# A change to a kernel

A Trainium2 kernel in raw Bass. Each change is traced through the code before it is run; then its result is given, and at the end why.

## The inputs

The reference program's inputs, by name, type and shape:

~~~text
L0_attn_x: float32 [16, 512, 128]
L0_attn_qkv_w: float32 [128, 128]
L0_attn_temp: float32 [16, 1]
L0_attn_out_w: float32 [128, 128]
L0_attn_out_b: float32 [128]
L0_ffn_W1: float32 [4, 128, 512]
L0_ffn_b1: float32 [4, 512]
L0_ffn_W2: float32 [4, 512, 128]
L0_ffn_b2: float32 [4, 128]
L0_ffn_Wg: float32 [128, 4]
L0_ffn_bg: float32 [4]
L1_attn_w_qkv: float32 [128, 384]
L1_attn_w_proj: float32 [128, 128]
L1_attn_b_proj: float32 [128]
L1_ffn_expert_sel: float32 [32, 128]
L1_ffn_keys: float32 [32, 128, 64]
L1_ffn_values: float32 [32, 64, 128]
~~~

## The kernel

This version passes the check below. Parts that the changes do not touch are left out, as marked.

~~~python
from contextlib import ExitStack
import numpy as np
import concourse.bass as bass
from concourse import mybir
ALU = mybir.AluOpType
ACT = mybir.ActivationFunctionType
AXX = mybir.AxisListType.X
F32 = mybir.dt.float32
F32R = mybir.dt.float32r
BF16 = mybir.dt.bfloat16
FP16 = mybir.dt.float16
P = 128
D = 128
BATCH, SEQ = 16, 512
BLK = SEQ // P
TILES = BATCH
PAIRS = TILES // 2
HEADS, HD = 16, 8
E0, FF0 = 4, 512
# ... lines 20 to 28 left out
GROUPS, HPG = 4, 4
VC = 3 * HD + 1
# ... lines 31 to 38 left out
def token_constants():
# ... lines 40 to 46 left out
    for part in range(3):
# ... lines 48 to 50 left out
    small = np.zeros((P, 64), np.float32)
    small[0:4, 0] = small[4:8, 1] = small[8:12, 2] = 1
    small[0, 3] = small[1, 4] = small[2, 5] = 1
# ... lines 54 to 85 left out
def macaron(nc, x_in, w, const, out):
    whole = ExitStack()
    with whole:
        def sem(name):
            return whole.enter_context(nc.semaphore(name))
        def persistent(name, shape, dt=F32):
            return whole.enter_context(nc.sbuf_tensor(name, shape, dt))
        ps = whole.enter_context(nc.psum_tensor("ps", [P, 8, 512], F32))
        x = persistent("x", [P, TILES * BLK, D])
        ident = persistent("ident", [P, P])
        ident_b = persistent("ident_b", [P, P], BF16)
        small = persistent("small", [P, 64])
# ... lines 98 to 101 left out
        router1 = persistent("router1", [P, E1])
# ... lines 103 to 110 left out
        def early_sb(name, shape, dt=F32):
            return early.enter_context(nc.sbuf_tensor(name, shape, dt))
        stage = [early_sb(f"stage{b}", [P, 2048]) for b in range(2)]
        w1_hl = early_sb("w1_hl", [P, 2, E0, FF0], F32R)
        w2_hl = early_sb("w2_hl", [P, 2, FB0, E0 * D], F32R)
        sel_expert = early_sb("sel_expert", [P, E0, P], BF16)
        gate_w = early_sb("gate_w", [P, E0])
        gate_b = early_sb("gate_b", [P, E0])
        bias_m = early_sb("bias_m", [P, 2, 512], BF16)
        ones3 = early_sb("ones3", [P, P], BF16)
# ... lines 121 to 127 left out
        qkv_f = early_sb("qkv_f", [P, 2, P])
        qkvT_hl = early_sb("qkvT_hl", [P, 2, P], F32R)
        out_b0 = early_sb("out_b0", [P, D])
        temp_b = early_sb("temp_b", [P, HEADS])
        temp_ind = early_sb("temp_ind", [P, HEADS])
        head_rows = early_sb("head_rows", [P, P])
        with ExitStack() as once_own:
            bias_f = once_own.enter_context(nc.sbuf_tensor("bias_f", [P, 2, 512], F32))
            bias_p = once_own.enter_context(nc.sbuf_tensor("bias_p", [P, 3, 2, 512], BF16))
            bias_r = once_own.enter_context(nc.sbuf_tensor("bias_r", [P, 2, 2, 512], F32))
        ffn0_own = ExitStack()
        def ffn0_sb(name, shape, dt=F32):
            return ffn0_own.enter_context(nc.sbuf_tensor(name, shape, dt))
# ... lines 141 to 146 left out
        def att0_sb(name, shape, dt=F32):
            return att0_own.enter_context(nc.sbuf_tensor(name, shape, dt))
# ... lines 149 to 165 left out
        def ffn1_memory():
            with ExitStack() as own:
                def sb(name, shape, dt=F32):
                    return own.enter_context(nc.sbuf_tensor(name, shape, dt))
# ... lines 170 to 181 left out
        def late_sb(name, shape, dt=F32):
            return late.enter_context(nc.sbuf_tensor(name, shape, dt))
        w_qk = late_sb("w_qk", [P, 4, 2, P], F32R)
        w_v = late_sb("w_v", [P, P])
        w_o = late_sb("w_o", [P, P])
        out_b1 = late_sb("out_b1", [P, D])
        stack_sel = late_sb("stack_sel", [P, GROUPS, 4, P], F32R)
# ... lines 189 to 192 left out
        ident_r = late_sb("ident_r", [P, P], F32R)
        k_pad = late_sb("k_pad", [P, HEADS, SEQ], F32R)
# ... lines 195 to 197 left out
        shift = late_sb("shift", [P, 2, BLK, P], F32R)
        with ExitStack() as once_own:
            stage_l = [once_own.enter_context(nc.sbuf_tensor(f"stage_l{b}", [P, 2048], F32)) for b in range(2)]
# ... lines 201 to 204 left out
        v_parts = [late_sb(f"v_parts{b}", [P, BLK, HEADS, VC], BF16) for b in range(2)]
        o_sum = late_sb("o_sum", [P, HPG * BLK, HD])
        o_rcp = late_sb("o_rcp", [P, HPG * BLK])
        o_all = late_sb("o_all", [P, BLK, D])
        oT = late_sb("oT", [P, SEQ])
# ... lines 210 to 215 stand in the diff
        def sig(ph, name):
            ph = KIND[ph]
            if (ph, name) not in signals:
                signals[ph, name] = sem(f"{name}_{ph}")
            return signals[ph, name]
        class Chain:
# ... lines 222 to 226 left out
            def step(self, ins):
                self.n += 1
                return ins.then_inc(self.s, 1)
            def settle(self):
                self.eng.wait_ge(self.s, self.t * self.per + self.n)
# ... lines 232 to 234 left out
        def pass_wait(eng, s, value):
            if eng not in passed:
                passed[eng] = sem(f"passed{len(passed)}")
            eng.wait_ge(s, value)
            eng.sem_inc(passed[eng], 1)
# ... lines 240 to 269 left out
        PASS1, PASS2, OB, MISC = 0, 2, 6, 7
# ... lines 271 to 278 left out
        views = w
        staged = [(v, n) for v, n in views["staged"]]
        @block.sync
# ... lines 282 to 309 stand in the diff
                    (out_b1[:], views["out_b1"].partition_broadcast(P)),
                    (cos_t[:], const["cos"]), (sin_t[:], const["sin"])]):
                sp.dma_start(dst, src).then_inc(sig(4, "tables"), 16)
            for n, (v, cols) in enumerate(views["staged_late"]):
                m = n + len(staged)
                sp.dma_start(stage_l[n][:, 0:cols], v).then_inc(w_in, 16)
                sp.wait_ge(w_in, 16 * (m + 1))
            ov = out.rearrange("t (p b) d -> p t b d", p=P)
            with sp.Fori(0, TILES) as t:
                sp.wait_ge(sig(5, "x_done"), (t + TILES) * 4 + 4)
                sp.dma_start(ov[:, bass.ds(t, 1)], xs[:, bass.ds(t, 1)]).then_inc(stored, 16)
            sp.wait_ge(stored, 16 * TILES)
        @block.gpsimd
        def _(pool):
            pool.memset(neg_half[:], -0.5)
            pool.memset(ones3[:], 0.0)
            pool.memset(bias_f[:], 0.0).then_inc(setup, 1)
            for b in range(2):
                last = pool.memset(onehotT[b][:], 0.0)
            last.then_inc(setup, 1)
            def rstd_of(ph):
                def head(t, p):
                    ve = sig(ph, "var_eps")
                    pass_wait(pool, sig(ph, "meanvar"), t + 1)
                    pool.tensor_scalar(var_eps[:], meanvar[:, :, 1], LN_EPS, None, ALU.add).then_inc(ve, 1)
# ... lines 335 to 338 left out
                def step(t, fb, more):
                    if fb == LEAD and more:
                        rstd_of(ph)(t + 1, 0)
                    if fb in POOL_FB:
                        pool.wait_ge(sig(ph, "hi"), t * FB1 + fb + 1)
                        s = fb % RING1
                        pool.tensor_tensor(m["lo"][:, s], m["m32"][:, s], m["hi"][:, s].bitcast(F32),
                                           ALU.subtract).then_inc(sig(ph, "lo_pool"), 1)
# ... lines 347 to 356 left out
            for ph in range(3):
                if ph == 1:
                    for b in range(2):
                        last = pool.memset(pi[b][:], 0.0)
                    last.then_inc(sig(1, "zeroed"), 1)
                with pool.Fori(FIRST[ph], FIRST[ph] + TILES) as t:
                    rstd_of(ph)(t, 0)
                    if ph == 1:
                        pool.wait_ge(sig(1, "xn"), t + 1)
                        xt = x[:, bass.ds(t * BLK, BLK), :]
                        pool.tensor_tensor(xt, xt, out_b0[:].unsqueeze(1).broadcast_to([P, BLK, D]),
                                           ALU.add).then_inc(sig(1, "biased"), 1)
                barrier(pool, ph + 1)
            for ph in (3, 4, 5):
                if ph in FFN1_PH:
                    m = ffn1_mem
                    for b in range(2):
                        last = pool.memset(m["gateT"][b][:], 0.0)
# ... lines 375 to 384 stand in the diff
                        pool.tensor_tensor(xt, xt, out_b1[:].unsqueeze(1).broadcast_to([P, BLK, D]),
                                           ALU.add).then_inc(sig(4, "biased"), 1)
                    def x_low(t, p):
# ... lines 388 to 390 left out
                    def rope_sum(t, a):
# ... lines 392 to 394 left out
                        pool.tensor_tensor(rope[:, 2], rope[:, 0], rope[:, 1],
                                           ALU.add).then_inc(sig(4, "rope_sum"), 1)
# ... lines 397 to 400 left out
                    def value_rest(t, p, i):
                        pool.wait_ge(sig(4, "v_part"), t * 2 + i + 1)
                        parts = v_parts[p][:, :, :, HD * i:HD * i + HD]
# ... lines 404 to 407 left out
                    def step4(t, p, h, more):
# ... lines 409 to 415 left out
                        pool.wait_ge(sig(4, "prob"), t * 2 * HEADS + 2 * h + 2)
# ... lines 417 to 421 left out
                        if h in (7, 8) and more:
                            rope_low(n, q, h - 7)
                        if h in (9, 12) and more:
# ... lines 425 to 435 stand in the diff
                            step4(t, p, h, True)
                    def body4(t, p, more):
                        for h in range(EARLY, HEADS):
# ... lines 439 to 445 left out
        def _(act):
            def copy(o, i):
                return act.activation(o, i, ACT.Copy)
            def transposed(ph, t, p):
                act.wait_ge(sig(ph, "tr"), t + 1)
                copy(xnT[:], wide(TR)).then_inc(sig(ph, "xnT"), 1)
                copy(xnT_hl[p][:, 0, :], wide(TR)).then_inc(sig(ph, "x_hi"), 1)
            def ffn0(ph):
                def hot(t, p):
                    act.wait_ge(sig(ph, "hotT"), t + 1)
                    src = wide(SM, dt=BF16)[0:3 * E0, 512:1024]
                    copy(onehotT[p][0:3 * E0, :], src).then_inc(sig(ph, "onehotT"), 1)
                def head(t, p):
                    transposed(ph, t, p)
                    if ph == 0:
                        act.wait_ge(setup, 2)
                    hot(t, p)
                def body(t, p, more):
                    for fb in range(FB0):
# ... lines 465 to 467 left out
                        copy(g_hi[:, fb, :], g32[:, fb, :]).then_inc(sig(ph, "g_hi"), 1)
# ... lines 469 to 473 left out
            def ffn1(ph):
# ... lines 475 to 482 left out
                def high(t, fb):
                    act.wait_ge(sig(ph, "m"), t * FB1 + fb + 1)
                    copy(m["hi"][:, fb % RING1], m["m32"][:, fb % RING1]).then_inc(sig(ph, "hi"), 1)
                def y_out(t):
                    act.wait_ge(sig(ph, "y"), t + 1)
                    copy(m["yT"][:], wide(Y1)).then_inc(sig(ph, "yT"), 1)
                def step(t, p, fb, more, before=None):
                    act.wait_ge(sig(ph, "h"), t * FB1 + fb + 1)
                    act.activation(m["relu"][:, fb % 4, :], wide(h1_bank[fb]), ACT.Relu)\
                       .then_inc(sig(ph, "relu"), 1)
                    if fb > 0:
                        high(t, fb - 1)
                    elif before is not None:
                        high(before, FB1 - 1)
                    if more and fb == 8:
                        transposed(ph, t + 1, 1 - p)
                    if more and fb == 10:
                        sigmoid(t + 1, 1 - p)
                    if more and fb == 15:
                        gateT(t + 1, 1 - p)
                def head(t, p):
                    transposed(ph, t, p)
                    sigmoid(t, p)
                    act.wait_ge(sig(ph, "zeroed"), 1 + FIRST[ph] // TILES)
# ... lines 507 to 521 left out
            def attention0():
                ph = 1
                def step(t, k, here):
                    if here(0):
                        act.wait_ge(sig(ph, "piT"), t + 1)
                        copy(piT[:], wide(PT)).then_inc(sig(ph, "piT_sb"), 1)
                    if here(1):
                        act.wait_ge(sig(ph, "s_shift"), t + 2)
                        act.activation(sexp[:], sexp[:], ACT.Exp).then_inc(sig(ph, "s_exp"), 1)
                    if here(2):
                        transposed(ph, t + 2, k % 2)
                    if here(0):
                        act.wait_ge(sig(ph, "pi_rows"), t + 1)
                        act.activation(pi_rows[:], wide(PR), ACT.Copy, accum_out=pi_sum[:])\
                           .then_inc(sig(ph, "pi_sum"), 1)
                    if here(2):
                        act.wait_ge(sig(ph, "w"), t + 3)
                        a = (k + 2) % 4
                        act.activation(wsq[a][:], wide(WT), ACT.Square, accum_out=norm2[:])\
                           .then_inc(sig(ph, "wsq"), 1)
                        copy(w32[a][:], wide(WT)).then_inc(sig(ph, "w32"), 1)
                three_deep(act, step)
            def attention1():
                ph = 4
                one_row = small[:, 10:11]
                def queries(t, g, dst, name):
                    act.wait_ge(sig(ph, name), t * GROUPS + g + 1)
                    copy(dst, wide(MISC)).then_inc(sig(ph, name + "_sb"), 1)
                def key_pads(t, g):
# ... lines 551 to 555 left out
                    last.then_inc(sig(ph, "k_pad"), 1)
                def head_a(t, p):
                    act.wait_ge(sig(ph, "tr"), t + 1)
                    copy(xnT[:], wide(MISC)).then_inc(sig(ph, "xnT"), 1)
                    copy(xnT_hl[p][:, 0, :], wide(MISC)).then_inc(sig(ph, "x_hi"), 1)
                def head_b(t, p):
                    act.wait_ge(sig(ph, "v"), t + 1)
                    copy(v32[:], rows4(MISC)).then_inc(sig(ph, "v32"), 1)
                    part(t, p, 0)
                def part(t, p, i):
# ... lines 566 to 570 left out
                    copy(v_parts[p][:, :, :, HD * i:HD * i + HD], src[:].rearrange("p b (h d) -> p b h d", d=HD))\
                        .then_inc(sig(ph, "v_part" if i < 2 else "v_parts"), 1)
                def rope_high(t, p, a):
                    act.wait_ge(sig(ph, "rope_sum"), t * 2 + a + 1)
                    copy(qk_hl[p][:, a, 0], rope[:, 2]).then_inc(sig(ph, "qk_hi"), 1)
                def exps(t, h):
                    s = h % HP
                    for half in range(2):
                        act.wait_ge(sig(ph, "st"), t * 2 * HEADS + 2 * h + half + 1)
# ... lines 580 to 582 left out
                def project(t):
                    act.wait_ge(sig(ph, "oT"), t + 1)
                    copy(oT[:], wide(MISC)).then_inc(sig(ph, "oT_sb"), 1)
# ... lines 586 to 624 left out
                def head(t, p):
# ... lines 626 to 631 left out
                    act.wait_ge(sig(ph, "zeroed"), 1)
# ... lines 633 to 661 left out
        def _(dve):
            def copy(o, i):
                return dve.tensor_copy(o, i)
            def sub(o, a, b):
                return dve.tensor_tensor(o, a, b, ALU.subtract)
            once = Chain(dve, sem("dve_once"), 0)
# ... lines 668 to 674 stand in the diff
                    last = once.step(sub(pieces[1], src, pieces[0].bitcast(F32)))
                once.settle()
                dve.sem_inc(stage_free, 1)
            def flat(ap):
                dims = "abcd"[:len(ap.shape) - 1]
                return ap if len(ap.shape) == 2 else ap.rearrange(f"p {' '.join(dims)} -> p ({' '.join(dims)})")
# ... lines 681 to 684 left out
            def normalise(ph, t, part):
                if part == 0:
# ... lines 687 to 695 left out
                else:
                    dve.wait_ge(sig(ph, "rstd"), t + 1)
                    for b in range(BLK):
                        last = dve.tensor_scalar(xn[:, b, :], x_block(ph, t, b),
                                                 meanvar[:, b, 0:1], rstd[:, b:b + 1],
                                                 ALU.subtract, ALU.mult)
                    last.then_inc(sig(ph, "xn"), 1)
# ... lines 703 to 740 stand in the diff
                def route(t, p):
                    rc.tile(t)
                    dve.wait_ge(sig(ph, "lg"), t + 1)
                    lg = ps[:, SM, 0:BLK * E0].rearrange("p (b e) -> p b e", e=E0)
                    bc = [P, BLK, E0]
                    rc.step(dve.tensor_tensor(logit[:], lg, gate_b[:].unsqueeze(1).broadcast_to(bc), ALU.add))
                    rc.settle()
                    rc.step(dve.tensor_reduce(best[:], logit[:], AXX, ALU.max))
                    rc.settle()
                    rc.step(dve.tensor_tensor(equal[:], logit[:], best[:].unsqueeze(2).broadcast_to(bc),
                                              ALU.is_equal))
                    rc.settle()
                    rc.step(dve.tensor_tensor(equal[:], equal[:], small[:, 6:10].unsqueeze(1).broadcast_to(bc),
                                              ALU.mult))
                    rc.settle()
                    rc.step(dve.tensor_reduce(first[:], equal[:], AXX, ALU.max))
                    rc.settle()
                    rc.step(dve.tensor_tensor(logit[:], equal[:], first[:].unsqueeze(2).broadcast_to(bc),
                                              ALU.is_equal))
                    rc.settle()
                    rc.step(dve.tensor_scalar(half_hot[p][:], logit[:], 0.5, None, ALU.mult))
# ... lines 762 to 765 left out
                    dve.sem_inc(sig(ph, "hot"), 1)
                def masked(t, p, e):
                    dve.wait_ge(sig(ph, "mask"), t * E0 + e + 1)
                    dve.tensor_tensor(x_masked[p][:, e], xnT_hl[p][:].bitcast(F32),
                                      wide(MASK + e % 2).unsqueeze(1).broadcast_to([P, 2, SEQ]),
                                      ALU.mult).then_inc(sig(ph, "x_masked"), 1)
                def g_low(t, fb):
                    dve.wait_ge(sig(ph, "g_hi"), t * FB0 + fb + 1)
                    sub(g_lo[:, fb], g32[:, fb], g_hi[:, fb].bitcast(F32)).then_inc(sig(ph, "g_lo"), 1)
                def add_y(t, p, tb):
                    dve.wait_ge(sig(ph, "y"), t * BLK + tb + 1)
                    xt = x_block(ph, t, tb)
                    for e in range(E0):
                        last = dve.scalar_tensor_tensor(
                            out=xt, in0=ps[:, Y0 + tb % 2, e * D:e * D + D].unsqueeze(1),
                            scalar=half_hot[p][:, tb, e:e + 1],
                            in1=xt, op0=ALU.mult, op1=ALU.add)
                        ac.step(last)
                        ac.settle()
                    dve.sem_inc(sig(ph, "x_done"), 1)
                def head(t, p):
                    if ph == 0:
# ... lines 788 to 797 stand in the diff
                    if more:
                        if ph == 0 and p == 1:
                            dve.wait_ge(x_rest, 16)
# ... lines 801 to 816 left out
            def ffn1(ph):
                m = ffn1_mem
                rc = Chain(dve, sig(ph, "route_steps"), 11)
                def top(t, stage):
                    if stage == 0:
# ... lines 822 to 825 left out
                        dve.sem_inc(sig(ph, "logit"), 1)
# ... lines 827 to 843 left out
                    if stage == 3:
# ... lines 845 to 847 left out
                        dve.sem_inc(sig(ph, "gates"), 1)
# ... lines 849 to 861 left out
                def add_y(t):
                    dve.wait_ge(sig(ph, "y_rows"), t + 1)
                    dve.scalar_tensor_tensor(out=x_tile(ph, t), in0=rows4(TR), scalar=0.5, in1=x_tile(ph, t),
                                             op0=ALU.mult, op1=ALU.add).then_inc(sig(ph, "x_done"), 4)
                def step(t, p, fb, more, before=None):
                    dve.wait_ge(sig(ph, "relu"), t * FB1 + fb + 1)
                    dve.tensor_tensor(m["m32"][:, fb % RING1], m["relu"][:, fb % 4], wide(G1 + fb % 2),
                                      ALU.mult).then_inc(sig(ph, "m"), 1)
                    if fb > 0:
                        low(t, fb - 1)
                    elif before is not None:
                        low(before, FB1 - 1)
                    if more and fb in (LEAD, LEAD + 1):
                        normalise(ph, t + 1, fb - LEAD)
                    if more and fb == 9:
                        x_low(ph, t + 1, 1 - p)
                    if more and fb in (10, 11, 12, 13):
                        top(t + 1, fb - 10)
# ... lines 880 to 897 left out
            def attention0():
# ... lines 899 to 901 left out
                def scaled(t):
# ... lines 903 to 911 left out
                    dve.sem_inc(sig(ph, "norm_ind"), 1)
# ... lines 913 to 920 left out
                def softmax(t, p):
# ... lines 922 to 929 left out
                    dve.sem_inc(sig(ph, "pi"), 1)
# ... lines 931 to 946 left out
                def attended(t, k):
                    dve.wait_ge(sig(ph, "w32"), t + 1)
                    dve.scalar_tensor_tensor(out=outT[:], in0=w32[k][:], scalar=dots[:, 0:1], in1=pi_rows[:],
                                             op0=ALU.mult, op1=ALU.mult).then_inc(sig(ph, "outT"), 1)
                def add_y(t):
                    dve.wait_ge(sig(ph, "biased"), t + 1)
                    dve.wait_ge(sig(ph, "y"), t + 1)
                    dve.tensor_tensor(x_tile(ph, t), x_tile(ph, t), rows4(YA), ALU.add)\
                       .then_inc(sig(ph, "x_done"), 4)
                def step(t, k, here):
                    if here(1):
                        scaled(t + 1)
                    if here(2):
                        normalise(ph, t + 2, 1)
                    if here(1):
                        shifted(t + 1)
                    if here(-1):
                        add_y(t - 1)
                    if here(1):
                        softmax(t + 1, (k + 1) % 2)
                    if here(2):
                        x_low(ph, t + 2, k % 2)
                    if here(0):
                        minus_attn(t, k)
                    if here(3):
                        normalise(ph, t + 3, 0)
                    if here(0):
# ... lines 974 to 979 stand in the diff
                    dve.wait_ge(sig(ph, "qk"), t * 4 + i + 1)
                    if i == 2:
                        dve.wait_ge(sig(ph, "rope_sum"), t * 2 + 1)
                    dve.tensor_tensor(rope[:, i % 2], wide(MISC), (cos_t, sin_t)[i % 2][:],
                                      ALU.mult).then_inc(sig(ph, "qk_read"), 1)
# ... lines 985 to 989 left out
                def minus_max(t, g):
                    dve.wait_ge(sig(ph, "qmax"), (t * GROUPS + g + 1) * 16)
                    to = shift[:, g % 2].rearrange("p b (j r) -> p b j r", r=32)[:, :, :, 3 * HD]
                    dve.tensor_scalar(to, qmax[:, g % 2].rearrange("p j b -> p b j"), -1.0, None,
                                      ALU.mult).then_inc(sig(ph, "shift"), 1)
                def low(t, h):
                    dve.wait_ge(sig(ph, "prob"), t * 2 * HEADS + 2 * h + 1)
                    s, kb = h % HP, slice(0, BLK - POOL_KB)
                    sub(prob_lo[:, s, kb], prob[:, s, kb], prob_hi(s)[:, kb]).then_inc(sig(ph, "lo_dve"), 1)
                def output(t, g):
                    dve.wait_ge(sig(ph, "pv"), (t * GROUPS + g + 1) * HPG)
                    o = ps[:, OB, 0:HPG * BLK * VC].rearrange("p (n c) -> p n c", c=VC)
                    dve.tensor_reduce(o_sum[:], o[:, :, 0:3 * HD].rearrange("p n (k d) -> p n d k", k=3),
                                      AXX, ALU.add)
# ... lines 1004 to 1008 left out
                    last = dve.tensor_tensor(to, src, rcp.unsqueeze(3).broadcast_to([P, HPG, BLK, HD]), ALU.mult)
                    if g == GROUPS - 1:
                        last.then_inc(sig(ph, "o_all"), 1)
# ... lines 1012 to 1017 stand in the diff
                        maxima(t, h // HPG, h % HPG)
                        if h == HPG - 1:
                            minus_max(t, 0)
                    for h in range(EARLY):
                        step(t, p, h, True)
                def add_projected(t):
                    dve.wait_ge(sig(ph, "y"), t + 1)
                    dve.wait_ge(sig(ph, "biased"), t + 1)
                    dve.tensor_tensor(x_tile(ph, t), x_tile(ph, t), rows4(MISC), ALU.add)\
                       .then_inc(sig(ph, "x_done"), 4)
                def step(t, p, h, more, before=None):
                    n = t + 1
                    if h == 1 and more:
# ... lines 1031 to 1041 stand in the diff
                        low(before, HEADS - 1)
                    if h == 6 and more:
                        rotary(n, 1)
                    if ahead < HEADS or more:
                        maxima(t + ahead // HEADS, ahead % HEADS // HPG, ahead % HPG, (2, 3))
                    if h % HPG == 0 and h > 0:
                        output(t, h // HPG - 1)
                    if h == 0 and before is not None:
                        output(before, GROUPS - 1)
                    if h == 2 and before is not None:
                        add_projected(before)
                    if ahead % HPG == HPG - 1 and (ahead < HEADS or more):
                        minus_max(t + ahead // HEADS, ahead % HEADS // HPG)
                def body(t, p, more):
                    for h in range(EARLY, HEADS):
# ... lines 1057 to 1059 left out
                            step(t + 1, 1 - p, h, two_more(t), before=t)
                    else:
                        low(t, HEADS - 1)
                        output(t, GROUPS - 1)
# ... lines 1064 to 1069 stand in the diff
            barrier(dve, 1)
            dve.wait_ge(sig(1, "zeroed"), 1)
            attention0()
            barrier(dve, 2)
            ffn0(2)
# ... lines 1075 to 1090 stand in the diff
            barrier(dve, 6)
        @block.tensor
        def _(pe):
            def three(dst, w_hi, w_lo, x_hi, x_lo, start=True, stop=True):
# ... lines 1095 to 1097 left out
            def transpose_in(ph, t, bank):
                pe.wait_ge(sig(ph, "xn"), t + 1)
                for b in range(BLK):
                    last = pe.transpose(rows4(bank)[:, b], xn[:, b], ident[:])
                last.then_inc(sig(ph, "tr"), 1)
            def route(ph, t, weights, n):
                pe.wait_ge(sig(ph, "xnT"), t + 1)
                for b in range(BLK):
                    dst = ps[:, SM, b * E0:b * E0 + E0] if n == E0 else rows4(SM)[:, b, 0:n]
                    last = pe.matmul(dst, xnT[:, b * P:b * P + P], weights, start=True, stop=True)
                last.then_inc(sig(ph, "lg"), 1)
            def ffn0(ph):
                def hotT(t):
                    pe.wait_ge(sig(ph, "hot"), t + 1)
                    dst = wide(SM, dt=BF16)[0:3 * E0, 512:1024]
# ... lines 1113 to 1115 left out
                def mask(t, p, e):
                    if e == 0:
                        pe.wait_ge(sig(ph, "onehotT"), t + 1)
                    if e >= 2:
                        pe.wait_ge(sig(ph, "x_masked"), t * E0 + e - 1)
                    pe.matmul(wide(MASK + e % 2), sel_expert[:, e], onehotT[p][:], start=True, stop=True)\
                      .then_inc(sig(ph, "mask"), 1)
                def up(t, p, fb):
# ... lines 1124 to 1126 left out
                    pe.matmul(dst, bias_m[:, 0, fb * P:fb * P + P], onehotT[p][:], start=True, stop=False)
                    for e in range(E0):
                        if fb == 0:
                            pe.wait_ge(sig(ph, "x_masked"), t * E0 + e + 1)
                        c = slice(fb * P, fb * P + P)
                        last = three(dst, w1_hl[:, 0, e, c], w1_hl[:, 1, e, c], x_masked[p][:, e, 0],
                                     x_masked[p][:, e, 1], start=False, stop=(e == E0 - 1))
                    last.then_inc(sig(ph, "h"), 1)
                def down(t, tb):
# ... lines 1136 to 1140 left out
                    pe.matmul(dst, ones3[:], bias_m[:, 1], start=True, stop=False)
                    c = slice(tb * P, tb * P + P)
                    for fb in range(FB0):
                        if tb == 0 and fb > 0:
                            pe.wait_ge(sig(ph, "g_lo"), t * FB0 + fb + 1)
                        pe.matmul(dst, g_hi[:, fb, c], w2_hl[:, 0, fb], start=False, stop=False)
                        pe.matmul(dst, g_hi[:, fb, c], w2_hl[:, 1, fb], start=False, stop=False)
                        last = pe.matmul(dst, g_lo[:, fb, c], w2_hl[:, 0, fb], start=False,
# ... lines 1149 to 1167 stand in the diff
                            hotT(n)
                            mask(n, q, 0)
                            mask(n, q, 1)
                        if more and tb == 1:
# ... lines 1172 to 1174 left out
            def ffn1(ph):
                m = ffn1_mem
                def gateT(t, p):
                    pe.wait_ge(sig(ph, "gates"), t + 1)
                    for b in range(BLK):
                        last = pe.transpose(wide(TR, dt=BF16)[0:3 * E1, b * P:b * P + P], m["parts"][:, b],
                                            ident_b[:])
# ... lines 1182 to 1208 left out
                def step(t, p, fb, more, before=None):
                    if before is not None and fb == LEAD - 1:
                        down(before, fb - LEAD + FB1)
                    up(t, p, fb)
                    if fb >= LEAD:
                        down(t, fb - LEAD)
                    elif before is not None and fb < LEAD - 1:
                        down(before, fb - LEAD + FB1)
                    if more and fb == 7:
                        transpose_in(ph, t + 1, TR)
                    if more and fb == 9:
                        route(ph, t + 1, router1[:], E1)
                    if more and fb == 15:
                        gateT(t + 1, 1 - p)
# ... lines 1223 to 1245 left out
                def step(t, k, here):
                    if here(0):
                        pe.wait_ge(sig(ph, "pi"), t + 1)
                        for b in range(BLK):
                            last = pe.transpose(rows4(PT)[:, b], pi[k % 2][:, b], ident[:])
                        last.then_inc(sig(ph, "piT"), 1)
                    if here(1):
                        pe.wait_ge(sig(ph, "norm_ind"), t + 2)
                        for b in range(BLK):
                            last = pe.matmul(ps[:, SC, b * HEADS:b * HEADS + HEADS],
                                             wsq[(k + 1) % 4][:, b * P:b * P + P], norm_ind[:],
                                             start=True, stop=True)
                        last.then_inc(sig(ph, "s"), 1)
                    if here(-1):
                        pe.wait_ge(sig(ph, "outT"), t)
                        for b in range(BLK):
                            last = pe.matmul(rows4(YA)[:, b], outT[:, b * P:b * P + P], qkv_f[:, 1],
                                             start=True, stop=True)
                        last.then_inc(sig(ph, "y"), 1)
                    if here(2):
                        transpose_in(ph, t + 2, TR)
                    if here(0):
                        pe.wait_ge(sig(ph, "piT_sb"), t + 1)
                        pe.matmul(wide(PR), head_rows[:], piT[:], start=True, stop=True)\
                          .then_inc(sig(ph, "pi_rows"), 1)
                    if here(2):
                        pe.wait_ge(sig(ph, "x_lo"), t + 3)
                        xh = xnT_hl[k % 2]
                        three(wide(WT), qkvT_hl[:, 0], qkvT_hl[:, 1], xh[:, 0], xh[:, 1])\
                            .then_inc(sig(ph, "w"), 1)
                three_deep(pe, step)
            def attention1():
# ... lines 1278 to 1304 left out
                def pass2(t, h, half, first=False):
                    if h % HPG == 0 and half == 0:
                        pe.wait_ge(sig(ph, "qsh_sb"), t * GROUPS + h // HPG + 1)
                    for b in (2 * half, 2 * half + 1):
                        if b % 2 == 0 and not first:
                            pe.wait_ge(sig(ph, "prob"), t * 2 * HEADS + 2 * h - 1 + b // 2)
# ... lines 1311 to 1314 left out
                def values(t, h, p):
                    pe.wait_ge(sig(ph, "lo_pool"), t * HEADS + h + 1)
                    pe.wait_ge(sig(ph, "lo_dve"), t * HEADS + h + 1)
# ... lines 1318 to 1320 left out
                    if h == 0:
                        pe.wait_ge(sig(ph, "v_parts"), t + 1)
# ... lines 1323 to 1356 left out
                def shifted(t, g, p):
                    pe.wait_ge(sig(ph, "shift"), t * GROUPS + g + 1)
# ... lines 1359 to 1431 left out
                def step(t, p, h, more, before=None):
                    first = h == 0 and before is None
                    ahead = h + AHEAD
                    scores = ahead < HEADS or more
                    t1, g, j = t + ahead // HEADS, ahead % HEADS // HPG, ahead % HPG
                    pass2(t, h, 0, first)
                    small_work(t, p, h, more, before)
                    if scores:
                        pass1(t1, g, j, (2,))
                    pass2(t, h, 1, first)
                    if scores:
                        pass1(t1, g, j, (3,))
                    if h > 0:
                        values(t, h - 1, p)
                    elif before is not None:
                        values(before, HEADS - 1, 1 - p)
                    pass1_ahead(t, h + 1, more)
                    late_work(t, p, h, more, before)
                def pass1_ahead(t, h, more):
                    ahead = h + AHEAD
# ... lines 1452 to 1459 stand in the diff
                    for i in range(1, 4):
                        bank_read("qk_read", t * 4 + i)
                        head_qk(t, p, i)
                    bank_read("qk_read", t * 4 + 4)
                    for g in range(2):
# ... lines 1465 to 1467 left out
                        bank_read("k_pad", t * GROUPS + g + 1)
# ... lines 1469 to 1478 left out
                def body(t, p, more):
                    for h in range(EARLY, HEADS):
# ... lines 1481 to 1483 left out
                            step(t + 1, 1 - p, h, two_more(t), before=t)
                    else:
                        values(t, HEADS - 1, p)
# ... lines 1487 to 1494 stand in the diff
            barrier(pe, 2)
            ffn0(2)
            barrier(pe, 3)
# ... lines 1498 to 1503 left out
def kernel(**inputs):
# ... lines 1505 to 1508 left out
    qkv = a("L1_attn_w_qkv").reshape(D, 3, HEADS, HD // 2, 2)
    swapped = qkv[..., ::-1]
    w_qk = np.stack([qkv[:, 1], swapped[:, 1], qkv[:, 0], swapped[:, 0]], axis=1).reshape(D, 4 * P)
    data = {
        "x": a("L0_attn_x"), "gate_w": a("L0_ffn_Wg"), "gate_b": a("L0_ffn_bg"),
        "b1": a("L0_ffn_b1"), "b2": a("L0_ffn_b2").reshape(1, E0 * D),
        "W1": a("L0_ffn_W1").transpose(1, 0, 2).reshape(D, E0 * FF0),
# ... lines 1516 to 1532 left out
    const = {k[2:]: v for k, v in d.items() if k.startswith("c_")}
    weights = dict(
        gate_w=d["gate_w"], gate_b=d["gate_b"], b1=d["b1"], b2=d["b2"], router1=d["selT"],
        qkv_w=d["qkv_wT"], out_w=d["out_wT"], out_b0=d["out_b0"], temp=d["temp"],
        w_v=d["w_v"], w_o=d["w_o"], out_b1=d["out_b1"],
        staged=[
# ... lines 1539 to 1550 left out
~~~

## The check

Each version is built for the chip and then run in the instruction-level simulator with its race detector on. The run must end, and the outputs must be finite and agree with the reference within bounds. A version can fail by a data race, a semaphore race, a deadlock, NaN or inf, wrong values, a read of memory that it has not written, or a refusal by the build. The simulator fills memory that was never written with NaN and refuses most reads of bytes that still belong to an earlier tile.

## Change 1, to the kernel above

~~~diff
--- before.py
+++ after.py
@@ -210,6 +210,7 @@
         late.close()
         x_first, x_rest, w_in, stage_free = sem("x_first"), sem("x_rest"), sem("w_in"), sem("stage_free")
         consts, setup = sem("consts"), sem("setup")
+        early_in, bias_in = sem("early_in"), sem("bias_in")
         phase_end = sem("phase_end")
         stored = sem("stored")
         signals = {}
@@ -282,28 +283,31 @@
         def _(sp):
             xv = x_in.rearrange("t (p b) d -> p t b d", p=P)
             xs = x[:, :, :].rearrange("p (t b) d -> p t b d", b=BLK)
-            sp.dma_start(ident[:], const["ident"]).then_inc(consts, 16)
-            sp.dma_start(small[:], const["small"]).then_inc(consts, 16)
             sp.dma_start(xs[:, 0:2], xv[:, 0:2]).then_inc(x_first, 16)
-            sp.dma_start(gate_w[:], views["gate_w"]).then_inc(consts, 16)
-            sp.dma_start(gate_b[:], views["gate_b"].partition_broadcast(P)).then_inc(consts, 16)
+            sp.dma_start(ident[:], const["ident"]).then_inc(early_in, 16)
+            sp.dma_start(small[:], const["small"]).then_inc(early_in, 16)
+            sp.dma_start(gate_w[:], views["gate_w"]).then_inc(early_in, 16)
+            sp.dma_start(gate_b[:], views["gate_b"].partition_broadcast(P)).then_inc(early_in, 16)
+            for n in range(2):
+                sp.dma_start(stage[n][:, 0:staged[n][1]], staged[n][0]).then_inc(w_in, 16)
             sp.wait_ge(setup, 1)
             for part in range(3):
-                sp.dma_start(bias_f[E0 * part:E0 * part + E0, 0, :], views["b1"]).then_inc(consts, 16)
-                sp.dma_start(bias_f[part:part + 1, 1, :], views["b2"]).then_inc(consts, 16)
-            sp.dma_start(router1[:], views["router1"]).then_inc(consts, 16)
-            sp.dma_start(qkv_f[:, 0, :], views["qkv_w"]).then_inc(consts, 16)
-            sp.dma_start(qkv_f[:, 1, :], views["out_w"]).then_inc(consts, 16)
-            sp.dma_start(out_b0[:], views["out_b0"].partition_broadcast(P)).then_inc(consts, 16)
-            sp.dma_start(temp_b[:], views["temp"].partition_broadcast(P)).then_inc(consts, 16)
-            sp.dma_start(head_rows[:], const["head_rows"]).then_inc(consts, 16)
+                sp.dma_start(bias_f[E0 * part:E0 * part + E0, 0, :], views["b1"]).then_inc(bias_in, 16)
+                sp.dma_start(bias_f[part:part + 1, 1, :], views["b2"]).then_inc(bias_in, 16)
+            sp.wait_ge(w_in, 16 * 2)
             for n, (v, cols) in enumerate(staged):
                 if n >= 2:
                     sp.wait_ge(stage_free, n - 1)
-                sp.dma_start(stage[n % 2][:, 0:cols], v).then_inc(w_in, 16)
-                sp.wait_ge(w_in, 16 * (n + 1))
-                if n == 1:
-                    sp.dma_start(xs[:, 2:TILES], xv[:, 2:TILES]).then_inc(x_rest, 16)
+                    sp.dma_start(stage[n % 2][:, 0:cols], v).then_inc(w_in, 16)
+                    if n == 2:
+                        sp.dma_start(xs[:, 2:TILES], xv[:, 2:TILES]).then_inc(x_rest, 16)
+                        sp.dma_start(router1[:], views["router1"]).then_inc(consts, 16)
+                        sp.dma_start(qkv_f[:, 0, :], views["qkv_w"]).then_inc(consts, 16)
+                        sp.dma_start(qkv_f[:, 1, :], views["out_w"]).then_inc(consts, 16)
+                        sp.dma_start(out_b0[:], views["out_b0"].partition_broadcast(P)).then_inc(consts, 16)
+                        sp.dma_start(temp_b[:], views["temp"].partition_broadcast(P)).then_inc(consts, 16)
+                        sp.dma_start(head_rows[:], const["head_rows"]).then_inc(consts, 16)
+                    sp.wait_ge(w_in, 16 * (n + 1))
             sp.wait_ge(phase_end, 4 * 4)
             for n, (dst, src) in enumerate([
                     (w_v[:], views["w_v"]), (w_o[:], views["w_o"]),
@@ -375,10 +379,6 @@
                     last.then_inc(sig(ph, "zeroed"), 1)
                     over_tiles(pool, ph, *low_parts(ph, m))
                 else:
-                    pool.memset(shift[:].bitcast(F32), 0.0)
-                    for b in range(2):
-                        pool.memset(v_parts[b][:, :, :, VC - 1:VC], 1.0)
-                    pool.memset(k_pad[:].bitcast(F32), 0.0).then_inc(sig(4, "zeroed"), 1)
                     def bias(t):
                         pool.wait_ge(sig(4, "xn"), t + 1)
                         xt = x[:, bass.ds(t * BLK, BLK), :]
@@ -425,11 +425,16 @@
                             value_rest(n, q, (h - 9) // 3)
                     def head4(t, p):
                         rstd_of(4)(t, p)
+                        pool.memset(shift[:].bitcast(F32), 0.0)
+                        for b in range(2):
+                            pool.memset(v_parts[b][:, :, :, VC - 1:VC], 1.0)
+                        pool.wait_ge(sig(4, "tables"), 16 * 5)
                         bias(t)
                         x_low(t, p)
                         for a in range(2):
                             rope_sum(t, a)
                             rope_low(t, p, a)
+                        pool.memset(k_pad[:].bitcast(F32), 0.0).then_inc(sig(4, "zeroed"), 1)
                         for i in range(2):
                             value_rest(t, p, i)
                         for h in range(EARLY):
@@ -668,7 +673,7 @@
             def unstage(n, pieces):
                 cols = (staged + list(views["staged_late"]))[n][1]
                 src = (stage[n % 2] if n < len(staged) else stage_l[n - len(staged)])[:, 0:cols]
-                dve.wait_ge(w_in, 16 * (n + 1))
+                dve.wait_ge(w_in, 16 * max(n + 1, 2))
                 last = once.step(copy(pieces[0], src))
                 if len(pieces) == 2:
                     once.settle()
@@ -703,38 +708,37 @@
             def x_low(ph, t, p):
                 dve.wait_ge(sig(ph, "x_hi"), t + 1)
                 sub(xnT_hl[p][:, 1, :], xnT[:], xnT_hl[p][:, 0, :].bitcast(F32)).then_inc(sig(ph, "x_lo"), 1)
-            dve.wait_ge(consts, 16 * 16)
-            dve.wait_ge(setup, 2)
-            resid = bias_f[:]
-            for part in range(3):
-                once.step(copy(bias_p[:, part], resid))
+            def bias_parts():
+                dve.wait_ge(bias_in, 16 * 6)
+                resid = bias_f[:]
+                for part in range(3):
+                    once.step(copy(bias_p[:, part], resid))
+                    once.settle()
+                    if part < 2:
+                        once.step(sub(bias_r[:, part], resid, bias_p[:, part]))
+                        once.settle()
+                        resid = bias_r[:, part]
+                for k in range(2):
+                    once.step(dve.tensor_scalar(bias_r[:, 0, k], bias_p[:, 0, k], small[:, 3 * k:3 * k + 1],
+                                                None, ALU.mult))
+                    once.settle()
+                    once.step(dve.scalar_tensor_tensor(out=bias_r[:, 1, k], in0=bias_p[:, 1, k],
+                                                       scalar=small[:, 3 * k + 1:3 * k + 2],
+                                                       in1=bias_r[:, 0, k], op0=ALU.mult, op1=ALU.add))
+                    once.settle()
+                    once.step(dve.scalar_tensor_tensor(out=bias_m[:, k], in0=bias_p[:, 2, k],
+                                                       scalar=small[:, 3 * k + 2:3 * k + 3],
+                                                       in1=bias_r[:, 1, k], op0=ALU.mult, op1=ALU.add))
+                once.step(dve.tensor_scalar(ones3[:], ones3[:], small[:, 11:12], None, ALU.add))
                 once.settle()
-                if part < 2:
-                    once.step(sub(bias_r[:, part], resid, bias_p[:, part]))
-                    once.settle()
-                    resid = bias_r[:, part]
-            for k in range(2):
-                once.step(dve.tensor_scalar(bias_r[:, 0, k], bias_p[:, 0, k], small[:, 3 * k:3 * k + 1], None,
-                                            ALU.mult))
+                dve.sem_inc(setup, 1)
+            def attention0_weights():
+                dve.wait_ge(consts, 16 * 6)
+                once.step(dve.tensor_tensor(temp_ind[:], temp_b[:], small[:, 16:16 + HEADS], ALU.mult))
+                once.step(copy(qkvT_hl[:, 0], qkv_f[:, 0]))
                 once.settle()
-                once.step(dve.scalar_tensor_tensor(out=bias_r[:, 1, k], in0=bias_p[:, 1, k],
-                                                   scalar=small[:, 3 * k + 1:3 * k + 2],
-                                                   in1=bias_r[:, 0, k], op0=ALU.mult, op1=ALU.add))
+                once.step(sub(qkvT_hl[:, 1], qkv_f[:, 0], qkvT_hl[:, 0].bitcast(F32)))
                 once.settle()
-                once.step(dve.scalar_tensor_tensor(out=bias_m[:, k], in0=bias_p[:, 2, k],
-                                                   scalar=small[:, 3 * k + 2:3 * k + 3],
-                                                   in1=bias_r[:, 1, k], op0=ALU.mult, op1=ALU.add))
-            once.step(dve.tensor_scalar(ones3[:], ones3[:], small[:, 11:12], None, ALU.add))
-            once.step(dve.tensor_tensor(temp_ind[:], temp_b[:], small[:, 16:16 + HEADS], ALU.mult))
-            unstage(0, (flat(sel_expert[:]),))
-            unstage(1, (flat(w1_hl[:, 0]), flat(w1_hl[:, 1])))
-            unstage(2, (flat(w2_hl[:, 0]), flat(w2_hl[:, 1])))
-            once.step(copy(ident_b[:], ident[:]))
-            once.step(copy(qkvT_hl[:, 0], qkv_f[:, 0]))
-            once.settle()
-            once.step(sub(qkvT_hl[:, 1], qkv_f[:, 0], qkvT_hl[:, 0].bitcast(F32)))
-            once.settle()
-            dve.sem_inc(setup, 1)
             def ffn0(ph):
                 rc = Chain(dve, sig(ph, "route_steps"), 8)
                 ac = Chain(dve, sig(ph, "add_steps"), BLK * E0)
@@ -788,10 +792,21 @@
                         dve.wait_ge(x_first, 16)
                     normalise(ph, t, 0)
                     normalise(ph, t, 1)
+                    if ph == 0:
+                        dve.wait_ge(early_in, 16 * 4)
+                        dve.wait_ge(setup, 2)
+                        once.step(copy(ident_b[:], ident[:]))
+                        once.settle()
                     x_low(ph, t, p)
                     route(t, p)
+                    if ph == 0:
+                        unstage(0, (flat(sel_expert[:]),))
+                        bias_parts()
+                        unstage(1, (flat(w1_hl[:, 0]), flat(w1_hl[:, 1])))
                     for e in range(E0):
                         masked(t, p, e)
+                    if ph == 0:
+                        unstage(2, (flat(w2_hl[:, 0]), flat(w2_hl[:, 1])))
                 def body(t, p, more):
                     n, q = t + 1, 1 - p
                     ac.tile(t)
@@ -974,6 +989,17 @@
                         attended(t, k)
                 normalise(ph, 0, 0)
                 three_deep(dve, step)
+            def attention1_weights():
+                dve.wait_ge(sig(4, "tables"), 16 * 5)
+                unstage(6, (flat(stack_sel[:]),))
+                qk_stage = stage_l[1][:, 0:4 * P].rearrange("p (a b) -> p a b", a=4)
+                dve.wait_ge(w_in, 16 * 8)
+                once.step(copy(w_qk[:, :, 0], qk_stage))
+                once.settle()
+                once.step(sub(w_qk[:, :, 1], qk_stage, w_qk[:, :, 0].bitcast(F32)))
+                once.step(copy(ident_r[:], ident[:]))
+                once.settle()
+                dve.sem_inc(sig(4, "weights"), 1)
             def attention1():
                 ph = 4
                 def rotary(t, i):
@@ -1012,6 +1038,7 @@
                 def head(t, p):
                     normalise(ph, t, 0)
                     normalise(ph, t, 1)
+                    attention1_weights()
                     for i in range(4):
                         rotary(t, i)
                     for h in range(AHEAD):
@@ -1031,11 +1058,11 @@
                         normalise(ph, n, 0)
                     if h == 2 and more:
                         normalise(ph, n, 1)
-                    if h in (6, 7, 8) and more:
-                        rotary(n, {6: 0, 7: 2, 8: 3}[h])
                     ahead = h + AHEAD
                     if ahead < HEADS or more:
                         maxima(t + ahead // HEADS, ahead % HEADS // HPG, ahead % HPG, (0, 1))
+                    if h in (6, 7, 8) and more:
+                        rotary(n, {6: 0, 7: 2, 8: 3}[h])
                     if h >= 1:
                         low(t, h - 1)
                     elif before is not None:
@@ -1064,6 +1091,7 @@
                         add_projected(t)
                 over_tiles(dve, ph, head, body)
             ffn0(0)
+            attention0_weights()
             unstage(3, (flat(sel_gate[:]),))
             unstage(4, (keys_hl[:, 0], keys_hl[:, 1]))
             unstage(5, (flat(vals_hl[:, 0]), flat(vals_hl[:, 1])))
@@ -1075,16 +1103,6 @@
             barrier(dve, 3)
             ffn1(3)
             barrier(dve, 4)
-            dve.wait_ge(sig(4, "tables"), 16 * 5)
-            unstage(6, (flat(stack_sel[:]),))
-            qk_stage = stage_l[1][:, 0:4 * P].rearrange("p (a b) -> p a b", a=4)
-            dve.wait_ge(w_in, 16 * 8)
-            once.step(copy(w_qk[:, :, 0], qk_stage))
-            once.settle()
-            once.step(sub(w_qk[:, :, 1], qk_stage, w_qk[:, :, 0].bitcast(F32)))
-            once.step(copy(ident_r[:], ident[:]))
-            once.settle()
-            dve.sem_inc(sig(4, "weights"), 1)
             attention1()
             barrier(dve, 5)
             ffn1(5)
@@ -1149,19 +1167,28 @@
                                          stop=(fb == FB0 - 1))
                     last.then_inc(sig(ph, "y"), 1)
                 def head(t, p):
+                    if ph == 0:
+                        pe.wait_ge(early_in, 16 * 4)
                     transpose_in(ph, t, TR)
                     route(ph, t, gate_w[:], E0)
                     hotT(t)
+                    if ph == 0:
+                        pe.wait_ge(stage_free, 1)
                     for e in range(E0):
                         mask(t, p, e)
                 def body(t, p, more):
                     n, q = t + 1, 1 - p
+                    if ph == 0:
+                        pe.wait_ge(setup, 3)
+                        pe.wait_ge(stage_free, 2)
                     for fb in range(FB0):
                         up(t, p, fb)
                         if more and fb == 1:
                             transpose_in(ph, n, TR)
                         if more and fb == 3:
                             route(ph, n, gate_w[:], E0)
+                    if ph == 0:
+                        pe.wait_ge(stage_free, 3)
                     for tb in range(BLK):
                         down(t, tb)
                         if more and tb == 0:
@@ -1452,8 +1479,8 @@
                     if ahead < HEADS or more:
                         pass1(t + ahead // HEADS, ahead % HEADS // HPG, ahead % HPG, (0, 1))
                 def head(t, p):
+                    transpose_in(ph, t, MISC)
                     pe.wait_ge(sig(ph, "weights"), 1)
-                    transpose_in(ph, t, MISC)
                     head_v(t, p)
                     bank_read("v_part", 2 * t + 1)
                     head_qk(t, p, 0)
@@ -1487,8 +1514,6 @@
                         attended(t)
                         project(t)
                 over_tiles(pe, ph, head, body)
-            pe.wait_ge(consts, 16 * 16)
-            pe.wait_ge(setup, 3)
             ffn0(0)
             barrier(pe, 1)
             attention0()
~~~

### Trace

1. Hunks in order.
- Semaphores `early_in` and `bias_in` are added.
- SP: x tiles 0 and 1 load first. Four loads go on `early_in`, stages 0 and 1 on `w_in`, six bias loads on `bias_in`. `x_rest` and six `consts` loads follow stage 2.
- Pool, phase 4: the memsets of `shift`, `v_parts` and `k_pad` move into `head4`. A `tables` wait comes before `bias(t)`.
- `unstage` waits for `16 * max(n + 1, 2)`.
- DVE: the prologue becomes `bias_parts` and `attention0_weights`. `unstage(0..2)` and the `ident_b` copy go into the `ffn0` head.
- DVE: the late weights become `attention1_weights`, after `normalise`. `rotary` for h = 6, 7, 8 moves behind `maxima(..., (0, 1))`.
- PE: its start waits are removed. `early_in`, `stage_free` and `setup` waits enter `ffn0`. In attention1 the transpose precedes `weights`.

2. Counts. `early_in` gets ident, small, gate_w and gate_b, which is 64, and DVE and PE wait for 64. `bias_in` gets 3 × 2 loads, which is 96, and the wait is `16 * 6`. `consts` gets router1, two qkv_f halves, out_b0, temp and head_rows, which is 96, matching `16 * 6`. No printed line still waits for `16 * 16`.

3. Can `w_in` be met by a mixture of two DMAs in flight? Stages 0 and 1 share it. An intermediate count would prove nothing, since a DMA's engines finish independently, as the Trainium skill's DMA page says. Nobody waits for 16, because `unstage(0)` and `unstage(1)` both wait for 32. SP also waits for 32 before loading stage 2. It then waits for 48 before stage 3, and so on up to 96. The late loads reach 112 and 128, matching `unstage(6)` and `16 * 8`. Every wait sees only full sums.

4. Stage reuse. Load 2 into `stage[0]` waits `stage_free` 1, given after `unstage(0)` settles. Load 3 waits 2, load 4 waits 3, load 5 waits 4. DVE gives 1, 2 and 3 in the head and 4 after `ffn0(0)`. SP parks at n = 5 during phase 0, but `x_rest` and `consts` were issued at n = 2. DVE's wait for `x_rest` in body p = 1 therefore needs only `stage_free` 1, already given in the head. No cycle.

5. The removed PE waits covered ident, gate_w, ident_b, sel_expert, bias_m, ones3, w1_hl and w2_hl.
- ident and gate_w: `pe.wait_ge(early_in, 16 * 4)` precedes `transpose_in` and `route`.
- ident_b: its copy settles before DVE's `route`, and `hotT` waits for `hot`, which comes after that.
- sel_expert: `stage_free` 1.
- bias_m and ones3: `setup` 3, incremented after the final settle.
- w1_hl and w2_hl: `stage_free` 2 before `up`, 3 before `down`.
- qkv_f, qkvT_hl and head_rows: first used after barrier 1, and DVE reaches that barrier after `attention0_weights`. Pool's out_b0 in phase 1 and router1 in phase 3 lie behind the same barrier.

6. `setup`. Pool gives 1 and 2. DVE waits for 2 in the head before adding the third. SP's wait for 1 covers the `bias_f` memset. DVE's wait for 2 covers the `ones3` memset. ACT keeps its wait for 2 before writing `onehotT`.

7. Cycle in the first head? DVE does route, unstage 0, bias, unstage 1, then `masked(0)`. PE's `mask(0)` needs `stage_free` 1 and `onehotT`, both earlier. `mask(2)` needs `x_masked` 1. `unstage(2)` needs load 2, released by `stage_free` 1. PE's body waits for values DVE gives without needing the body. It ends.

8. Memory: `bias_f`, `bias_p` and `bias_r` are freed before the `ffn0_sb` names are allocated, so those names can share bytes. `bias_parts` now runs after `route`. Does route write into those bytes while the bias DMAs land? The declarations at 141-146 are left out. `onehotT` was already memset with nothing ordering it against the bias loads in the passing version, so it cannot lie there. `x_masked` is written by DVE after the bias settle, and `g32` only after `up`, behind `setup` 3. xn, xnT and xnT_hl serve all phases. `logit`, `equal` and `half_hot` are declared in unseen lines, so this stays an open risk, not a shown fault.

9. DVE's same-engine chains. Every dependent step in `bias_parts` has `once.settle()` between, as does the `qkvT_hl` copy before its subtraction. `temp_ind` settles before attention0. The `once` count grows in emitted order, and the heads appear to be emitted once ahead of the tile loop; `over_tiles` is left out.

10. Phase 4, unordered reads. Pool's `bias` reads out_b1. Formerly `xn` implied `tables`; now `pool.wait_ge(sig(4, "tables"), 16 * 5)` stands there, and five loads feed it. PE reads w_v in `head_v` after `weights`, hence after tables. cos_t and sin_t are read after `attention1_weights`. PE's early transpose reads xn and ident into MISC, all settled after barrier 4.

11. `stage_l` bytes are freed before `v_parts`. The old memset of `v_parts` was already unordered with the `stage_l` DMA, so the two do not overlap. Work now possible before `weights` includes stats, meanvar, var_eps, rstd, xn, xnT, xnT_hl, x, `shift` and `v_parts` column 24. `shift` and `k_pad` are allocated ahead of `stage_l`. rope is written by DVE only after its settle.

12. `zeroed` now comes after both `rope_low` calls. Does ACT wait on it before giving `qk_hi`? ACT's wait comes after six unseen head lines. Pool needs `rope_high(0)` and `rope_high(1)` from ACT first. Pool does `value_rest` only after `rope_low`, so any `part(1)` must follow the rope work. Two ropes, head_a and head_b fit in those lines, but the order is not printed. The `shift` memset still precedes `zeroed` in Pool's order, and DVE's `minus_max` is downstream of `k_pad` through PE's scores.

13. The `rotary` move. At h = 7, `maxima(0, 1)` needs the scores PE issued in `pass1_ahead` at step 6, before PE's step-7 `small_work`. Those need DVE's step-6 `maxima(2, 3)`, already done, and `values(5)`, whose low parts DVE gives in step 6. Nothing printed in PE's step 6 needs step 7's rotary. At h = 8 it is the same with `values(6)`. At h = 6, PE's `pass1(2)` gets its bank sooner. No new cycle is visible.

14. Weighing: no printed line yields a failure. The riskiest new access is Pool's early read of out_b1, closed by the `tables` wait. Remaining doubt lies in the unseen `ffn0_sb` list (a race) and in ACT's order around `zeroed` (a deadlock). The forecast is a pass.

Verdict before the run: it passes the check (chance of passing: 84 in 100).

### Result

The version passed the check.

## Why change 1 passed

A near version failed with a data race:

~~~text
RaceCondition: Single-core race (core 0)
READ(out_b1) without proper synchronization with prior op WRITE(out_b1) that updates tables_4 to 48, but this READ only waited on tables_4 >= 0. The prior op is SDMA packets on HWDGE queue of SP (qSPDynamicHW) engines 0,1,2,3,4,5,6,7,8,9,10,11,12,13,14,15 (#26 on engine 0).
Prior Instruction I-89 :  SP DMACopy out=[dt.float32@out_b1_set:[[128, 128], [1, 128]]] in=[dt.float32@in_out_b1_set:[[0, 128], [1, 128]]] queue=qSPDynamicHW mode=Copy oob_is_err=True cce_op=AluOpType.bypass single_packet=False ant_dge_precooked=True  update:S[tables_4]+=16
[cut]
~~~

From that version to this one:

~~~diff
--- before.py
+++ after.py
@@ -429,4 +429,5 @@
                         for b in range(2):
                             pool.memset(v_parts[b][:, :, :, VC - 1:VC], 1.0)
+                        pool.wait_ge(sig(4, "tables"), 16 * 5)
                         bias(t)
                         x_low(t, p)
~~~

The change moves `attention1_weights()`, whose first line is the DVE wait for `tables`, behind both `normalise` calls. `xn` can therefore be signalled before the tables have landed. Pool's `bias(t)` waits only for `xn` and then reads `out_b1`. Before the change the DVE waited for `tables` ahead of `attention1()`, so `xn` carried that order to Pool.

The new line in `head4`, `pool.wait_ge(sig(4, "tables"), 16 * 5)`, restores it. Five loads give 80, and `out_b1` is the third, ending at 48. The full 80 is the right count: by the Trainium skill's DMA page, loads in flight that share a semaphore can mix their partial increments.

The near version lacks exactly this line. Its message names a read of `out_b1` that "only waited on tables_4 >= 0" against the SP copy that updates `tables_4` to 48. The reader is likely Pool's add in `bias`, since the printed message does not name it. The deciding rule, that each engine reading a DMA's bytes needs an order after its completion, comes from the message and the DMA page.

The trace in hindsight. Step 10 decided it: "Formerly `xn` implied `tables`" and the new Pool wait are the true cause and cure. One phrase there is false: "all settled after barrier 4". `xn` is written by `normalise` after that barrier, and `pe.wait_ge(sig(ph, "xn"), t + 1)` orders the transpose. The other numbers recount correctly: 64, 96, 96, `w_in` up to 128, and `tables` 80. Steps 8, 9, 12 and 13 rested partly on left-out lines: the phase-0 buffer list, `over_tiles`, ACT's head, and PE's small work. The pass settles the doubts about shared bytes in step 8 and about a deadlock at `zeroed` in step 12 for the simulator; no run on the chip is shown.

To carry over. When an engine's wait for a DMA is moved behind the signal it gives to others, list each engine that relied on that signal to reach the loaded bytes, and check that each now has its own wait for the full count, or waits for a later signal or a barrier that the first engine gives after its moved wait.
